# Row-maximum path of the attention reworked: block transpose on the vector engine, DMA into one shift row, and the PSUM banks it frees

A Trainium2 kernel in raw Bass, reviewed for correctness before it was run.

## The reference

~~~python
import numpy as np
import jax
import jax.numpy as jnp
def _softmax(x, axis=-1):
    return jax.nn.softmax(x, axis=axis)
def _gelu(x):
    return jax.nn.gelu(x, approximate=True)
def _silu(x):
    return jax.nn.silu(x)
def _sigmoid(x):
    return jax.nn.sigmoid(x)
def _layernorm(x, axis=-1, eps=1e-05):
    m = jnp.mean(x, axis=axis, keepdims=True)
    v = jnp.var(x, axis=axis, keepdims=True)
    return (x - m) / jnp.sqrt(v + eps)
def _scatter_add(tgt, idx, src, axis=0):
    return tgt.at[idx].add(src)
def _segment_sum(src, seg, n):
    return jax.ops.segment_sum(src, seg, n)
kernel_name = 'mk_xattn_seq_d1_seqx_r2_0a0028'
def setup_inputs(seed: int=0):
    np.random.seed(seed)
    _w = jnp.asarray
    def _rec_inputs():
        import jax
        import jax.numpy as jnp
        _rk = jax.random.key(seed)
        x = -0.0002928 + 1 * jax.random.normal(jax.random.fold_in(_rk, 1), (16, 512, 512), jnp.float32)
        _lenS = 512 - jax.random.randint(jax.random.fold_in(_rk, 7), (16,), 0, max(1, 512 // 4) + 1, jnp.int32)
        _lenS2 = 77 - jax.random.randint(jax.random.fold_in(_rk, 8), (16,), 0, max(1, 77 // 4) + 1, jnp.int32)
        _ctx_1024P = jax.random.normal(jax.random.fold_in(_rk, 11), (16, 16, 512), jnp.float32)
        _ctx_1024c = jax.random.dirichlet(jax.random.fold_in(_rk, 511), 0.3 * jnp.ones((16,), jnp.float32), (16, 77))
        _ctx_1024t = jnp.einsum('bsk,bkd->bsd', _ctx_1024c, _ctx_1024P)
        _ctx_1024t = _ctx_1024t * jax.lax.rsqrt(jnp.mean(jnp.square(_ctx_1024t)) + 1e-12) * 0.953939
        ctx_1024 = -1.39393e-06 + 0.999914 * (_ctx_1024t + 0.3 * jax.random.normal(jax.random.fold_in(_rk, 611), (16, 77, 512), jnp.float32))
        return (x, ctx_1024)
    x, ctx_1024 = _rec_inputs()
    def _L0_xattn_setup():
        import jax, jax.numpy as jnp
        import numpy as np
        D_MODEL = 512
        NUM_HEADS = 16
        D_K = D_MODEL // NUM_HEADS
        def _layer_norm(x, gamma, beta, eps=1e-05):
            mu = jnp.mean(x, axis=-1, keepdims=True)
            var = jnp.mean(jnp.square(x - mu), axis=-1, keepdims=True)
            return (x - mu) * jax.lax.rsqrt(var + eps) * gamma + beta
        key = jax.random.key(seed)
        ks = jax.random.split(key, 12)
        B, S = (2, 1024)
        s = 1.0 / np.sqrt(D_MODEL)
        inp = {'query': jax.random.normal(ks[0], (B, S, D_MODEL), jnp.float32), 'key': jax.random.normal(ks[1], (B, S, D_MODEL), jnp.float32), 'value': jax.random.normal(ks[2], (B, S, D_MODEL), jnp.float32), 'Wq': jax.random.normal(ks[3], (D_MODEL, D_MODEL), jnp.float32) * s, 'bq': jnp.zeros((D_MODEL,), jnp.float32), 'Wk': jax.random.normal(ks[4], (D_MODEL, D_MODEL), jnp.float32) * s, 'bk': jnp.zeros((D_MODEL,), jnp.float32), 'Wv': jax.random.normal(ks[5], (D_MODEL, D_MODEL), jnp.float32) * s, 'bv': jnp.zeros((D_MODEL,), jnp.float32), 'Wo': jax.random.normal(ks[6], (D_MODEL, D_MODEL), jnp.float32) * s, 'bo': jnp.zeros((D_MODEL,), jnp.float32), 'ln_gamma': jnp.ones((D_MODEL,), jnp.float32), 'ln_beta': jnp.zeros((D_MODEL,), jnp.float32)}
        return inp
    _L0_xattn_all = _L0_xattn_setup()
    _L0_xattn_in = {k: v for k, v in _L0_xattn_all.items() if k in ('Wq', 'bq', 'Wk', 'bk', 'Wv', 'bv', 'Wo', 'bo', 'ln_gamma', 'ln_beta')}
    del _L0_xattn_all
    return {'x': x, 'ctx_1024': ctx_1024, 'L0_xattn_Wq': _L0_xattn_in['Wq'], 'L0_xattn_bq': _L0_xattn_in['bq'], 'L0_xattn_Wk': _L0_xattn_in['Wk'], 'L0_xattn_bk': _L0_xattn_in['bk'], 'L0_xattn_Wv': _L0_xattn_in['Wv'], 'L0_xattn_bv': _L0_xattn_in['bv'], 'L0_xattn_Wo': _L0_xattn_in['Wo'], 'L0_xattn_bo': _L0_xattn_in['bo'], 'L0_xattn_ln_gamma': _L0_xattn_in['ln_gamma'], 'L0_xattn_ln_beta': _L0_xattn_in['ln_beta']}
def reference(x, ctx_1024, L0_xattn_Wq, L0_xattn_bq, L0_xattn_Wk, L0_xattn_bk, L0_xattn_Wv, L0_xattn_bv, L0_xattn_Wo, L0_xattn_bo, L0_xattn_ln_gamma, L0_xattn_ln_beta):
    import jax
    import jax.numpy as jnp
    def _L0_xattn_ref(query, key, value, Wq, bq, Wk, bk, Wv, bv, Wo, bo, ln_gamma, ln_beta):
        import jax, jax.numpy as jnp
        import numpy as np
        D_MODEL = 512
        NUM_HEADS = 16
        D_K = D_MODEL // NUM_HEADS
        def _layer_norm(x, gamma, beta, eps=1e-05):
            mu = jnp.mean(x, axis=-1, keepdims=True)
            var = jnp.mean(jnp.square(x - mu), axis=-1, keepdims=True)
            return (x - mu) * jax.lax.rsqrt(var + eps) * gamma + beta
        B, S, _ = query.shape
        def split_heads(x):
            return x.reshape(B, -1, NUM_HEADS, D_K).transpose(0, 2, 1, 3)
        Q = split_heads(query @ Wq + bq)
        K = split_heads(key @ Wk + bk)
        V = split_heads(value @ Wv + bv)
        scores = jnp.einsum('bhqd,bhkd->bhqk', Q, K) / np.sqrt(D_K).astype(np.float32)
        attn = jax.nn.softmax(scores, axis=-1)
        ctx = jnp.einsum('bhqk,bhkd->bhqd', attn, V)
        ctx = ctx.transpose(0, 2, 1, 3).reshape(B, S, D_MODEL)
        out = ctx @ Wo + bo
        return _layer_norm(out + query, ln_gamma, ln_beta)
    x = _L0_xattn_ref(x, ctx_1024, ctx_1024, L0_xattn_Wq, L0_xattn_bq, L0_xattn_Wk, L0_xattn_bk, L0_xattn_Wv, L0_xattn_bv, L0_xattn_Wo, L0_xattn_bo, L0_xattn_ln_gamma, L0_xattn_ln_beta)
    return x
_drawn_inputs = setup_inputs
def setup_inputs(seed=0):
    import zlib
    import numpy as np
    out = dict(_drawn_inputs(seed))
    spreads = {'L0_xattn_bq': (0.0, 0.397),
     'L0_xattn_bk': (0.0, 0.8),
     'L0_xattn_bv': (0.0, 0.1),
     'L0_xattn_bo': (0.0, 0.1),
     'L0_xattn_ln_gamma': (1.0, 0.2),
     'L0_xattn_ln_beta': (0.0, 0.1)}
    factors = {}
    for name, (base, spread) in spreads.items():
        noise = np.random.default_rng([zlib.crc32(name.encode()), seed]).standard_normal(out[name].shape)
        drawn = base * np.exp(spread * noise) if base else spread * noise
        out[name] = jnp.asarray(drawn.astype(out[name].dtype))
    for name, factor in factors.items():
        out[name] = (out[name] * factor).astype(out[name].dtype)
    return out
~~~

## The kernel before

This version passed the check below.

Parts that the change does not touch are left out, as marked.

~~~python
from contextlib import ExitStack
import concourse.bass as bass
from concourse import mybir
F32 = mybir.dt.float32
F32R = mybir.dt.float32r
ALU = mybir.AluOpType
ACT = mybir.ActivationFunctionType
AX_X = mybir.AxisListType.X
P = 128
D = 512
KC = D // P
DK = 32
HC = P // DK
NCH = D // P
HALF = 2 * HC
PAIR = 2 * NCH
EPS = 1e-5
LAG_SPLIT = -4
LAG_LOAD_X = -5
LAG_ROWMAX = 1
LAG_PV = 5
LAG_SCORE = 4
LAG_OUT = 9
LAG_NORM = 10
LAG_SCALE = 11
LAG_STORE = 12
V_FIRST = 4
V_SLOTS = (0, 1, 1, 2, 3, 3)
class Slot:
# ... lines 30 to 37 left out
    def is_first(self):
        return isinstance(self.u, int) and PAIR * self.u + self.k == 0
def at_least(engine, sem, value):
    if not isinstance(value, int) or value > 0:
        engine.wait_ge(sem, value)
def all_at_least(engine, *waits):
    for _, value in waits:
        if not isinstance(value, int):
            engine.compute_val(value)
    for sem, value in waits:
        at_least(engine, sem, value)
def v_tiles(B, S2):
# ... lines 50 to 57 left out
def project_context(nc, a, keep, kh_dram, kl_dram, v_dram, B, S2):
    NK = B * S2
    NT = 3
    N1 = V_FIRST * P
    cuts = [0, N1, N1 + (NK - N1) // 4 * 2, NK]
    tiles_k = [(c, cuts[i], cuts[i + 1]) for c in range(KC) for i in range(NT)]
    tiles_v = v_tiles(B, S2)[:V_FIRST]
    PK = 2 * NT
    CX = 3
    xt, xh, xl, y, wvh, wvl, bv_row = (keep[n] for n in ("xt", "xh", "xl", "y", "wvh", "wvl", "bv_row"))
    xt_in, xh_ready, xl_ready, v_stored, v_summed, v_out, const_pool = (
        keep[n] for n in ("xt_in", "xh_ready", "xl_ready", "v_stored", "v_summed", "v_out", "const_pool"))
    with ExitStack() as ctx:
        def sb(name, shape, dt):
            return ctx.enter_context(nc.sbuf_tensor(name, shape, dt))
        def sem(name):
            return ctx.enter_context(nc.semaphore(name))
        cx = sb("cx", [P, CX, NK], F32)
# ... lines 76 to 81 left out
        pk = [ctx.enter_context(nc.psum_tensor(f"pk{i}", [P, D], F32)) for i in range(PK)]
        pv = [ctx.enter_context(nc.psum_tensor(f"pvv{i}", [P, D], F32)) for i in range(2)]
# ... lines 84 to 94 left out
        with nc.Block() as block:
            @block.sync
            def _(sp):
                def load_xt(n):
                    if n >= 2:
                        sp.wait_ge(xh_ready, n - 1)
                        sp.wait_ge(xl_ready, n - 1)
                    sp.dma_start(xt[:, n % 2, :], a["x_t"][0, P * n:P * (n + 1), :]).then_inc(xt_in[n % 2], 16)
                def by_chunk(w):
                    return w.rearrange("(c p) n -> p c n", p=P)
# ... lines 105 to 110 left out
                sp.dma_start(bk_col[:], a["bk"]).then_inc(biases_in, 16)
                sp.dma_start(keep["bq_col"][:], a["bq"]).then_inc(keep["bq_in"], 16)
                sp.dma_start(bv_row[:], a["bv"].partition_broadcast(P)).then_inc(biases_in, 16)
                sp.dma_start(w_raw[1][:], by_chunk(a["Wv"])).then_inc(wv_in, 16)
                load_xt(0)
# ... lines 116 to 138 left out
            def _(act):
# ... lines 140 to 152 left out
                for kc in range(KC):
# ... lines 154 to 157 left out
                    high(first[3 * kc + 2], kv_high)
                act.wait_ge(biases_in, 32)
                for i in range(PK):
                    k_high(i)
                act.wait_ge(wv_in, 16)
                for kc in range(KC):
                    high(first[3 * KC + kc], kv_high)
                x_high(0)
                x_high(1)
                act.wait_ge(wq_in, 16)
                for i in range(PK, 2 * PK):
                    k_high(i)
# ... lines 170 to 174 left out
            def _(dve):
                def low(i):
                    raw, hi, lo = first[i]
                    dve.wait_ge(kv_high, i + 1)
                    nc.vector.tensor_tensor(lo, raw, hi.bitcast(F32), ALU.subtract).then_inc(kv_low, 1)
                def k_low(i):
                    c, lo, hi = tiles_k[i]
# ... lines 182 to 196 left out
                for i, (r, n) in enumerate(tiles_v):
                    dve.wait_ge(v_summed, i + 1)
                    if i >= 4:
                        dve.wait_ge(v_stored[i % 4], 16 * (i // 4))
                    nc.vector.tensor_tensor(y[0:n, i % 4, :], pv[i % 2][0:n, :], bv_row[0:n, :],
                                            ALU.add).then_inc(v_out, 1)
            @block.gpsimd
            def _(pool):
                ident = keep["ident"]
                nc.gpsimd.memset(ident[:], 0.0).then_inc(const_pool, 1)
                nc.gpsimd.memset(keep["kb0"][:].bitcast(F32), 0.0).then_inc(keep["kb0_zeroed"], 1)
                nc.gpsimd.memset(keep["ones"][:], 1.0)
                nc.gpsimd.memset(keep["minus_half"][:], -0.5)
                pool.wait_ge(const_pool, 1)
                nc.gpsimd.affine_select(out=ident[:], in_=ident[:], compare_op=ALU.not_equal, fill=1.0, base=0,
                                        pattern=[[-1, P]], channel_multiplier=1).then_inc(const_pool, 1)
                def x_low(n):
                    pool.wait_ge(xh_ready, n + 1)
                    nc.gpsimd.tensor_tensor(xl[:, 0, n, :], xt[:, n % 2, :], xh[:, 0, n, :].bitcast(F32),
                                            ALU.subtract).then_inc(xl_ready, 1)
                x_low(0)
                x_low(1)
                for i, (raw, hi, lo) in enumerate(second):
                    pool.wait_ge(q_high, i + 1)
                    nc.gpsimd.tensor_tensor(lo, raw, hi.bitcast(F32), ALU.subtract).then_inc(q_low, 1)
                x_low(2)
                x_low(3)
            @block.tensor
            def _(pe):
                def k_products(i, kc):
# ... lines 227 to 232 left out
                    if kc == KC - 1:
                        last.then_inc(k_summed, 1)
                for kc in range(KC):
                    for i in range(PK):
# ... lines 237 to 244 left out
                for i, (r, m) in enumerate(tiles_v):
                    if i >= 2:
                        pe.wait_ge(v_out, i - 1)
                    v_products(nc, keep, pv[i % 2], cx1, r, m).then_inc(v_summed, 1)
def attend(nc, a, keep, kh_dram, kl_dram, v_dram, out, B, S, S2):
    NG = B * NCH
    QT = S // P
    NM = B * QT
    NS = NM - QT
    assert QT == NCH and B % 2 == 0
    SCALE = float(DK) ** -0.5
    QI = 3 * DK
    KR = QI + HALF
    wqh, wql, woh, wol, bq_col = (keep[n] for n in ("wqh", "wql", "woh", "wol", "bq_col"))
    xt, xh, xl, y, ident, ones, minus_half, bv_row = (
        keep[n] for n in ("xt", "xh", "xl", "y", "ident", "ones", "minus_half", "bv_row"))
    ch, cl = keep["ch"], keep["cl"]
    xt_in, xh_ready, xl_ready, v_stored, v_summed, v_out = (
        keep[n] for n in ("xt_in", "xh_ready", "xl_ready", "v_stored", "v_summed", "v_out"))
    tiles_v = v_tiles(B, S2)
    VT = len(tiles_v)
    assert VT <= V_FIRST + len(V_SLOTS) and max(V_SLOTS) < LAG_PV
# ... lines 267 to 269 left out
    with ExitStack() as ctx:
        def sb(name, shape, dt):
            return ctx.enter_context(nc.sbuf_tensor(name, shape, dt))
        def psum(name):
            return ctx.enter_context(nc.psum_tensor(name, [P, 512], F32))
        def sem(name):
            return ctx.enter_context(nc.semaphore(name))
        qh, ql = (sb(n, [P, 2, 2, S], F32R) for n in ("qh", "ql"))
        z = sb("z", [P, 2, HALF, S], F32R)
        ks = sb("ks", [P, 2, NCH * HC, S2], F32R)
        kb = [keep["kb0"], sb("kb1", [P, NCH, HC * S2], F32R)]
        vb = sb("vb", [P, 2, D], F32)
        nm = sb("nm", [P, 2, QT, HALF], F32)
        prob = sb("prob", [P, HC, S], F32)
        rden = sb("rden", [P, S], F32)
        cx = sb("cxt", [P, 2, S], F32)
        xn = sb("xn", [P, 2, D], F32)
        gamma, beta, bo = (sb(n, [P, D], F32) for n in ("gamma_row", "beta_row", "bo_row"))
        stats = sb("stats", [P, 4, 6], F32)
        mv = sb("mv", [P, 4, 2], F32)
        ve, rstd, nmr = (sb(n, [P, 4, 1], F32) for n in ("ve", "rstd", "nmr"))
        p_q, p_t, p_v, p_d, p_o = (psum(n) for n in ("p_q", "p_t", "p_v", "p_d", "p_o"))
        p_s = [psum(f"p_s{i}") for i in range(2)]
        p_a = [psum("p_a"), p_s[0]]
        xn_in = [sem(f"xn_in{i}") for i in range(2)]
        kb_in = keep["kb_in"]
        ks_in = [sem(f"ks_in{i}") for i in range(2)]
        vb_in = [sem(f"vb_in{i}") for i in range(2)]
        wo_in = [sem(f"wo_in{i}") for i in range(2)]
        z_in = [sem(f"z_in{i}") for i in range(2)]
        stored = [sem(f"stored{i}") for i in range(4)]
        rows_in = sem("rows_in")
        x_last_in = [sem(f"x_last_in{t}") for t in range(QT)]
        q_summed, a_summed, t_done, s_summed, pv_summed, o_summed = (
            sem(n) for n in ("q_summed", "a_summed", "t_done", "s_summed", "pv_summed", "o_summed"))
        wo_high, qh_ready, shift_ready, prob_ready, ch_ready, normed = (
            sem(n) for n in ("wo_high", "qh_ready", "shift_ready", "prob_ready", "ch_ready", "normed"))
        ql_ready, max_ready, rden_ready, cx_ready, y_ready, stats_ready = (
            sem(n) for n in ("ql_ready", "max_ready", "rden_ready", "cx_ready", "y_ready", "stats_ready"))
        mv_ready, ve_ready, nmr_ready, const_dve, y_last_scaled, y_last_done = (
            sem(n) for n in ("mv_ready", "ve_ready", "nmr_ready", "const_dve", "y_last_scaled", "y_last_done"))
        xb_ready, rstd_ready, scaled, y_done, cl_ready, kb1_zeroed, xb_last_ready, wo_low = (
            sem(n) for n in ("xb_ready", "rstd_ready", "scaled", "y_done", "cl_ready", "kb1_zeroed",
                             "xb_last_ready", "wo_low"))
        Z_DMAS, KB_DMAS, KS_DMAS = 3 * HC, HC, 3
        last_banks = [(p_q, ql_ready, NG), (p_a[0], max_ready, NG * QT), (p_t, shift_ready, NG),
                      (p_s[0], prob_ready, NG * HC)]
        x_last = [xt[:, 0, :], xt[:, 1, :], vb[:, B % 2, :], bv_row[:]]
        ON_POOL = 2
        def rows(m):
            if isinstance(m.u, int) and PAIR * m.u + m.k >= NS:
                return x_last[m.k % QT]
# ... lines 322 to 349 left out
        def _(sp):
            def load_kb(b):
# ... lines 352 to 354 left out
                for j in range(HC):
                    sp.dma_start(kb[i][DK * j:DK * (j + 1), :, S2 * j:S2 * (j + 1)].bitcast(F32),
                                 src.rearrange("(c j d) k -> j d c k", j=HC, d=DK)[j]).then_inc(kb_in[i], 16)
            def load_ks(b):
                i = b.k // NCH % 2
                all_at_least(sp, (s_summed, b.over(NCH, -1, NCH * HC)))
                for part, src in enumerate((kh_dram, kl_dram, kh_dram)):
                    sp.dma_start(ks[DK * part:DK * (part + 1), i, :, :].bitcast(F32),
                                 src[b.over(NCH)].rearrange("(h d) k -> d h k", d=DK)).then_inc(ks_in[i], 16)
            def load_v(b):
                i = b.k // NCH % 2
                if isinstance(b.u, int) and b.u == 0:
                    tiles = range(-(-S2 // P) if b.is_first() else VT)
                    for j in range(min(4, len(tiles))):
                        sp.wait_ge(v_stored[j], 16 * len(tiles[j::4]))
                all_at_least(sp, (pv_summed, b.over(NCH, -1, NCH)))
                sp.dma_start(vb[0:S2, i, :], v_dram[b.over(NCH)]).then_inc(vb_in[i], 16)
            def load_xt(n):
                all_at_least(sp, (xh_ready, n.over(1, -1)), (xl_ready, n.over(1, -1)))
                sp.dma_start(xt[:, n.k % 2, :], xt_dram[n.over(1)]).then_inc(xt_in[n.k % 2], 16)
            for n in range(KC, -LAG_LOAD_X):
                load_xt(Slot(0, n))
            def load_wo(kc):
                if kc >= 2:
                    sp.wait_ge(wo_high, kc - 1)
                    sp.wait_ge(wo_low, kc - 1)
                sp.dma_start(xn[:, kc % 2, :], a["Wo"][P * kc:P * (kc + 1), :]).then_inc(wo_in[kc % 2], 16)
            for kc in range(2):
                load_wo(kc)
            def store_v(i):
                r, n = tiles_v[i]
                sp.wait_ge(v_out, i + 1)
                sp.dma_start(v_dram.rearrange("b k d -> (b k) d")[r:r + n, :],
                             y[0:n, i % 4, :]).then_inc(v_stored[i % 4], 16)
            def slot(g):
                if g.k % 2 == 0 and g.back(2).valid(NG):
                    c = g.back(2)
                    i = c.k // 2 % 2
                    all_at_least(sp, (qh_ready, c.over(1, 2)), (ql_ready, c.over(1, 2)),
                                 (s_summed, c.over(2, -1, HALF)))
                    for part, src in enumerate((qh, qh, ql)):
                        for j in range(HC):
                            sp.dma_start(z[DK * part:DK * (part + 1), i, j::HC, :].bitcast(F32),
                                         src[DK * j:DK * (j + 1), i, :, :].bitcast(F32)).then_inc(z_in[i], 16)
                if g.k % NCH == 1 and g.valid(NG):
                    load_ks(g.back(1))
# ... lines 401 to 409 left out
                if m.valid(NS):
                    if m.is_first():
                        sp.wait_ge(wo_low, KC)
                        sp.wait_ge(wo_high, KC)
                    all_at_least(sp, (y_ready, m.over(1, -1)))
                    sp.dma_start(xn[:, m.k % 2, :], x_dram[m.over(1)]).then_inc(xn_in[m.k % 2], 16)
                if last_batch_chunk(g, 1) == NCH - 1:
                    for t in range(QT):
                        if t == 0:
                            sp.wait_ge(xh_ready, NG)
                            sp.wait_ge(xl_ready, NG)
                        if t == 2:
                            sp.wait_ge(pv_summed, NG - NCH)
                        sp.dma_start(x_last[t], x_dram[NS + t]).then_inc(x_last_in[t], 16)
                if g.back(LAG_STORE).valid(NS):
# ... lines 425 to 427 left out
                if g.back(LAG_PV).is_first():
                    for row, src in ((gamma, "ln_gamma"), (beta, "ln_beta"), (bo, "bo")):
                        sp.dma_start(row[:], a[src].partition_broadcast(P)).then_inc(rows_in, 16)
                if g.back(LAG_PV + 1).is_first():
                    load_wo(2)
# ... lines 433 to 448 left out
        def _(pe):
            def project_q(g, kc):
                i, c = g.k // NCH % 2, g.k % NCH
                if kc == 0:
                    if c == 0:
                        pe.wait_ge(xh_ready, g.over(NCH, 1, KC))
                        pe.wait_ge(xl_ready, g.over(NCH, 1, KC))
                    at_least(pe, ql_ready, g.over(1))
                for n, (w, x) in enumerate(((wqh, xh), (wqh, xl), (wql, xh))):
                    last = nc.tensor.matmul(p_q[:], w[:, kc, P * c:P * (c + 1)], x[:, i, kc, :],
                                            start=(kc == 0 and n == 0), stop=(kc == KC - 1 and n == 2))
                if kc == KC - 1:
                    last.then_inc(q_summed, 1)
            def rowmax_scores(g, t):
                if t == 0:
                    pe.wait_ge(qh_ready, g.over(1, 1))
                    if g.k % NCH == 0:
                        pe.wait_ge(kb_in[g.k // NCH % 2], g.over(PAIR, 1, 16 * KB_DMAS))
                if t < 2:
                    at_least(pe, max_ready, g.over(1, -1, QT) + t + 3)
                else:
                    pe.wait_ge(max_ready, g.over(1, 0, QT) + t - 1)
                s = g.back(LAG_SCORE - LAG_ROWMAX)
                if t == 1 and s.valid(NG):
                    pe.wait_ge(prob_ready, s.over(1, 0, HC) + HC - 1)
                nc.tensor.matmul(p_a[t % 2][:, 0:HC * S2], qh[:, g.k // 2 % 2, g.k % 2, P * t:P * (t + 1)],
                                 kb[g.k // NCH % 2][:, g.k % NCH, :], start=True, stop=True).then_inc(a_summed, 1)
            def turn_maxima(g):
                pe.wait_ge(max_ready, g.over(1, 2, QT))
                at_least(pe, shift_ready, g.over(2, 0, 2))
                for t in range(QT):
                    last = nc.tensor.transpose(p_t[0:HALF, P * t:P * (t + 1)], nm[:, g.k // 2 % 2, t, :], ident[:])
                last.then_inc(t_done, 1)
            def scores(g, j):
                i, s, h = g.k // 2 % 2, HC * (g.k % 2) + j, HC * (g.k % NCH) + j
                if j == 0:
                    if g.is_first():
                        pe.wait_ge(const_dve, 1)
                    pe.wait_ge(z_in[i], g.over(4, 1, 16 * Z_DMAS))
                    pe.wait_ge(shift_ready, g.over(1, 1))
                    if g.k % NCH == 0:
                        pe.wait_ge(ks_in[g.k // NCH % 2], g.over(PAIR, 1, 16 * KS_DMAS))
                at_least(pe, prob_ready, g.over(1, 0, HC) + j - 1)
                if j == 0:
                    newest = g.back(LAG_ROWMAX - LAG_SCORE + 1)
                    pe.wait_ge(max_ready, newest.over(1, 1, QT) if newest.valid(NG) else NG * QT)
                nc.tensor.matmul(p_s[j % 2][0:S2, :], ks[0:KR, g.k // NCH % 2, h, :], z[0:KR, i, s, :],
                                 start=True, stop=True).then_inc(s_summed, 1)
            def values(g):
                pe.wait_ge(prob_ready, g.over(1, 1, HC))
                if g.k % NCH == 0:
                    pe.wait_ge(vb_in[g.k // NCH % 2], g.over(PAIR, 1, 16))
                if g.is_first():
                    pe.wait_ge(v_out, VT)
                at_least(pe, cx_ready, g.over(1))
                for j in range(HC):
# ... lines 505 to 507 left out
                for j in range(HC):
                    last = nc.tensor.matmul(p_d[DK * j:DK * (j + 1), :], ones[0:S2, :], prob[0:S2, j, :],
                                            start=True, stop=True)
                last.then_inc(pv_summed, 1)
            def project_out(m, kc):
                i, t = m.k // QT % 2, m.k % QT
                if kc == 0:
                    if m.is_first():
                        pe.wait_ge(wo_high, KC)
                        pe.wait_ge(wo_low, KC)
                    if t == 0:
                        pe.wait_ge(ch_ready, m.over(QT, 1, KC))
                        pe.wait_ge(cl_ready, m.over(QT, 1, KC))
                    at_least(pe, y_ready, m.over(1))
                for n, (x, w) in enumerate(((ch, woh), (ch, wol), (cl, woh))):
                    last = nc.tensor.matmul(p_o[:], x[:, i, kc, P * t:P * (t + 1)], w[:, kc, :],
                                            start=(kc == 0 and n == 0), stop=(kc == KC - 1 and n == 2))
                if kc == KC - 1:
                    last.then_inc(o_summed, 1)
            def project_last(c):
                pe.wait_ge(ch_ready, NG - NCH + c + 1)
                pe.wait_ge(cl_ready, NG - NCH + c + 1)
                steps = [(t, c) for t in range(QT - 1)]
                if c >= NCH - 2:
                    steps += [(QT - 1, kc) for kc in (range(NCH - 1) if c == NCH - 2 else (c,))]
                for t, kc in steps:
# ... lines 534 to 539 left out
                    if kc == KC - 1:
                        last.then_inc(o_summed, 1)
            def slot(g):
                q, r, s, v, o = g, g.back(LAG_ROWMAX), g.back(LAG_SCORE), g.back(LAG_PV), g.back(LAG_OUT)
                if v.valid(NG):
                    values(v)
                if g.k % 2 == 1 and g.back(3).valid(NG):
                    turn_maxima(g.back(3))
                if s.valid(NG):
                    scores(s, 0)
                    scores(s, 1)
                parts = [(project_q, q, kc) for kc in range(KC) if q.valid(NG)]
                parts += [(project_out, o, kc) for kc in range(KC) if o.valid(NS)]
                if len(parts) == 2 * KC:
# ... lines 554 to 566 left out
                for i in v_in_slot(g):
                    pe.wait_ge(v_out, i - 1)
                    r, n = tiles_v[i]
                    v_products(nc, keep, p_vp[i % 2], keep["cx2"], r - V_FIRST * P, n).then_inc(v_summed, 1)
                c = last_batch_chunk(g, LAG_PV + 1)
                if c is not None:
# ... lines 573 to 576 left out
        def _(act):
            def exp(g, j):
                act.wait_ge(s_summed, g.over(1, 0, HC) + j + 1)
                if j == 0:
                    at_least(act, pv_summed, g.over(1))
                nc.scalar.activation(prob[0:S2, j, :], p_s[j % 2][0:S2, :], ACT.Exp, scale=SCALE).then_inc(prob_ready, 1)
            def split_x_high(n):
                i = n.k // KC % 2
                act.wait_ge(xt_in[n.k % 2], n.over(2, 1, 16))
                if n.k % KC == 0:
                    at_least(act, q_summed, n.over(KC, -1, NCH))
                nc.scalar.copy(xh[:, i, n.k % KC, :], xt[:, n.k % 2, :]).then_inc(xh_ready, 1)
            def place_maxima(g, cc):
                i = g.k // 2 % 2
                if cc == 0:
                    act.wait_ge(t_done, g.over(2, 1))
                    at_least(act, s_summed, g.over(2, -1, HALF))
                nc.scalar.copy(z[QI:KR, i, HC * cc:HC * (cc + 1), :],
                               p_t[0:HALF, :].unsqueeze(1).broadcast_to([HALF, HC, S])).then_inc(shift_ready, 1)
            def q_high(g):
                i = g.k // 2 % 2
                act.wait_ge(q_summed, g.over(1, 1))
                at_least(act, a_summed, g.over(1, -3, QT))
                if g.k % 2 == 0:
                    at_least(act, z_in[i], g.over(4, 0, 16 * Z_DMAS))
                nc.scalar.activation(qh[:, i, g.k % 2, :], p_q[:], ACT.Identity,
                                     bias=bq_col[:, g.k % NCH:g.k % NCH + 1]).then_inc(qh_ready, 1)
            def ctx_high(g):
                i = g.k // NCH % 2
                act.wait_ge(cx_ready, g.over(1, 1))
                if g.is_first():
                    act.wait_ge(v_summed, VT)
                if g.k % NCH == 0:
                    at_least(act, o_summed, g.over(NCH, -1, QT))
                nc.scalar.copy(ch[:, i, g.k % NCH, :], cx[:, g.k % 2, :]).then_inc(ch_ready, 1)
            def normalize(m):
                i = m.k % 4
                act.wait_ge(nmr_ready, m.over(1, 1))
                nc.scalar.activation(rows(m), rows(m), ACT.Identity, bias=nmr[:, i, :],
                                     scale=rstd[:, i, :]).then_inc(normed, 1)
            def split_wo_high(kc):
                act.wait_ge(wo_in[kc % 2], 16 * (kc // 2 + 1))
                act.wait_ge(v_summed, VT)
                nc.scalar.copy(keep["woh"][:, kc, :], xn[:, kc % 2, :]).then_inc(wo_high, 1)
            act.wait_ge(keep["bq_in"], 16)
            def is_short(g):
                return not g.back(LAG_OUT).valid(NS) or not g.valid(NG)
            def leaves_maxima(g):
                return is_short(g) or not g.back(-1).valid(NG)
            def slot(g):
                s, v, m, n = g.back(LAG_SCORE), g.back(LAG_PV), g.back(LAG_NORM), g.back(LAG_SPLIT)
                turn = g.k % 2 == 1 and g.back(3).valid(NG)
                short = is_short(g)
                late_maxima = g.k % 2 == 0 and g.back(4).valid(NG) and leaves_maxima(g.back(1))
                if s.valid(NG):
                    exp(s, 0)
                    exp(s, 1)
                if n.valid(NG):
                    split_x_high(n)
                if s.valid(NG):
                    exp(s, 2)
                if s.valid(NG) and short:
                    exp(s, 3)
                if turn and short:
                    place_maxima(g.back(3), 0)
                if late_maxima:
                    place_maxima(g.back(4), 1)
                if g.valid(NG):
                    q_high(g)
                if s.valid(NG) and not short:
                    exp(s, 3)
                if turn and not short:
                    place_maxima(g.back(3), 0)
                if v.valid(NG):
                    ctx_high(v)
                if m.valid(NS):
                    normalize(m)
                if turn and not leaves_maxima(g):
                    place_maxima(g.back(3), 1)
                for kc in wo_in_slot(g):
                    split_wo_high(kc)
            run(act, slot)
            for m in range(NG + LAG_PV - LAG_NORM, NS + ON_POOL):
                normalize(Slot(0, m))
        @block.vector
        def _(dve):
            for i in range(2):
                for hf in range(2):
                    last = nc.vector.tensor_copy(ks[QI:KR, i, HALF * hf:HALF * (hf + 1), :],
                                                 ident[0:HALF, 0:HALF].unsqueeze(2).broadcast_to([HALF, HALF, S2]))
            last.then_inc(const_dve, 1)
            dve.wait_ge(keep["bq_in"], 16)
            def add_residual(m):
                i = m.k % 4
                dve.wait_ge(o_summed, m.over(1, 1))
                dve.wait_ge(xb_ready, m.over(1, 1))
                at_least(dve, stored[i], m.over(4, 0, 16))
                nc.vector.tensor_tensor(y[:, i, :], p_o[:], xn[:, m.k % 2, :], ALU.add).then_inc(y_ready, 1)
                dve.wait_ge(y_ready, m.over(1, 1))
                nc.vector.bn_stats(stats[:, i, :], y[:, i, :]).then_inc(stats_ready, 1)
            def invert_sums(g):
                dve.wait_ge(pv_summed, g.over(1, 1))
                nc.vector.reciprocal(rden[:], p_d[:]).then_inc(rden_ready, 1)
            def variance(m):
                i = m.k % 4
                nc.vector.bn_aggr(mv[:, i, :], stats[:, i, :]).then_inc(mv_ready, 1)
                dve.wait_ge(mv_ready, m.over(1, 1))
                nc.vector.tensor_scalar(ve[:, i, :], mv[:, i, 1:2], EPS, None, ALU.add).then_inc(ve_ready, 1)
            def divide(g):
                i = g.k % 2
                dve.wait_ge(rden_ready, g.over(1, 1))
                at_least(dve, ch_ready, g.over(1, -1))
                at_least(dve, cl_ready, g.over(1, -1))
                nc.vector.tensor_tensor(cx[:, i, :], p_v[:], rden[:], ALU.mult).then_inc(cx_ready, 1)
            def mean_over_std(m):
                i = m.k % 4
# ... lines 693 to 695 left out
            def q_low(g):
                i = g.k // 2 % 2
                dve.wait_ge(qh_ready, g.over(1, 1))
                if g.k % 2 == 0:
                    at_least(dve, z_in[i], g.over(4, 0, 16 * Z_DMAS))
                nc.vector.scalar_tensor_tensor(
                    out=ql[:, i, g.k % 2, :], in0=p_q[:], scalar=bq_col[:, g.k % NCH:g.k % NCH + 1],
                    in1=qh[:, i, g.k % 2, :].bitcast(F32), op0=ALU.add, op1=ALU.subtract).then_inc(ql_ready, 1)
            def row_maxima(g, t):
                i = g.k // 2 % 2
                dve.wait_ge(a_summed, g.over(1, 0, QT) + t + 1)
                if t == 0 and g.k % 2 == 0:
                    at_least(dve, t_done, g.over(2, -1))
                nc.vector.tensor_reduce(nm[:, i, t, HC * (g.k % 2):HC * (g.k % 2 + 1)],
                                        p_a[t % 2][:, 0:HC * S2].rearrange("p (h k) -> p h k", k=S2),
                                        AX_X, ALU.max, negate=True).then_inc(max_ready, 1)
            def slot(g):
                r, v, m = g.back(LAG_ROWMAX), g.back(LAG_PV), g.back(LAG_NORM)
                if m.valid(NS):
                    add_residual(m)
                    dve.wait_ge(stats_ready, m.over(1, 1))
                if v.valid(NG):
                    invert_sums(v)
# ... lines 719 to 729 left out
                    q_low(g)
                if r.valid(NG):
                    row_maxima(r, 2)
                    row_maxima(r, 3)
                if g.valid(NG) and spread:
                    q_low(g)
                if m.valid(NS):
                    mean_over_std(m)
                for i in v_in_slot(g):
                    dve.wait_ge(v_summed, i + 1)
                    dve.wait_ge(v_stored[i % 4], 16 * (i // 4))
                    n = tiles_v[i][1]
                    nc.vector.tensor_tensor(y[0:n, i % 4, :], p_vp[i % 2][0:n, :], bv_row[0:n, :],
                                            ALU.add).then_inc(v_out, 1)
            run(dve, slot)
            def add_last(t):
                dve.wait_ge(o_summed, NS + t + 1)
                dve.wait_ge(xb_last_ready, t + 1)
                nc.vector.tensor_tensor(x_last[t], last_banks[t][0][:], x_last[t], ALU.add).then_inc(y_ready, 1)
                dve.wait_ge(y_ready, NS + t + 1)
                nc.vector.bn_stats(stats[:, t, :], x_last[t]).then_inc(stats_ready, 1)
                dve.wait_ge(stats_ready, NS + t + 1)
                variance(Slot(0, NS + t))
# ... lines 753 to 775 left out
        @block.gpsimd
        def _(pool):
            nc.gpsimd.memset(kb[1][:].bitcast(F32), 0.0).then_inc(kb1_zeroed, 1)
            def split_x_low(n):
                i = n.k // KC % 2
                pool.wait_ge(xh_ready, n.over(1, 1))
                nc.gpsimd.tensor_tensor(xl[:, i, n.k % KC, :], xt[:, n.k % 2, :],
                                        xh[:, i, n.k % KC, :].bitcast(F32), ALU.subtract).then_inc(xl_ready, 1)
# ... lines 784 to 806 left out
            def slot(g):
# ... lines 808 to 822 left out
                for kc in wo_in_slot(g):
                    pool.wait_ge(wo_high, kc + 1)
                    nc.gpsimd.tensor_tensor(keep["wol"][:, kc, :], xn[:, kc % 2, :],
                                            keep["woh"][:, kc, :].bitcast(F32), ALU.subtract).then_inc(wo_low, 1)
# ... lines 827 to 841 left out
def xattn(nc, a, out):
    B, S, _ = a["x"].shape
    S2 = a["ctx_t"].shape[1] // B
    kh_dram = nc.dram_tensor("k_high", (D, B * S2), F32, kind="Internal").ap()
    kl_dram = nc.dram_tensor("k_low", (D, B * S2), F32, kind="Internal").ap()
    v_dram = nc.dram_tensor("v_all", (B, S2, D), F32, kind="Internal").ap()
    with ExitStack() as ctx:
        keep = {n: ctx.enter_context(nc.sbuf_tensor(n, [P, KC, D], F32R)) for n in ("wqh", "wql", "woh", "wol")}
        for n, shape, dt in (("bq_col", [P, KC], F32),
                             ("xt", [P, 2, S], F32),
                             ("xh", [P, 2, KC, S], F32R),
                             ("xl", [P, 2, KC, S], F32R),
                             ("y", [P, 4, D], F32),
                             ("kb0", [P, NCH, HC * S2], F32R),
                             ("bv_row", [P, D], F32),
                             ("ident", [P, P], F32), ("ones", [P, DK], F32), ("minus_half", [P, 1], F32)):
            keep[n] = ctx.enter_context(nc.sbuf_tensor(n, shape, dt))
        keep["wvh"], keep["wvl"] = keep["woh"], keep["wol"]
        n2, part = B * S2 - V_FIRST * P, 2 * KC * S
        assert n2 <= 2 * S
        for n in ("ch", "cl"):
            buffer = ctx.enter_context(nc.sbuf_tensor(n, [P, part], F32R))
            keep[n] = buffer[:].rearrange("p (b c s) -> p b c s", b=2, c=KC)
            keep.setdefault("cx2", []).append(buffer[:, 0:KC * n2].rearrange("p (c n) -> p c n", c=KC))
        for n in ("bq_in", "xh_ready", "xl_ready", "const_pool", "kb0_zeroed", "v_summed", "v_out"):
            keep[n] = ctx.enter_context(nc.semaphore(n))
        for n, count in (("xt_in", 2), ("v_stored", 4), ("kb_in", 2)):
            keep[n] = [ctx.enter_context(nc.semaphore(f"{n}{i}")) for i in range(count)]
        project_context(nc, a, keep, kh_dram, kl_dram, v_dram.rearrange("b k d -> (b k) d"), B, S2)
        attend(nc, a, keep, kh_dram, kl_dram, v_dram, out, B, S, S2)
def kernel(**inputs):
# ... lines 873 to 884 left out
    a = {n: nc.dram_tensor(f"in_{n}", v.shape, mybir.dt.from_np(v.dtype), kind="ExternalInput").ap()
         for n, v in arrays.items()}
    out = nc.dram_tensor("out_0_dram", x.shape, F32, kind="ExternalOutput").ap()
# ... lines 888 to 891 left out
~~~

## The change

The change takes the turning of the softmax row maxima off the tensor and scalar engines. The vector engine collects the negated maxima of eight heads in a zero-padded `[P, QT, 32]` tile and turns it with one 32×32 block transpose. Four small DMAs then lay the result as a single row 96 of `z`, against a row of ones in `ks`, so the score contraction shrinks from 104 rows to 97. The bank `p_t` is freed, so `p_a` gets two banks of its own and the waits that shared `p_s[0]` go away.

~~~diff
--- before.py
+++ after.py
@@ -64,10 +64,10 @@
     tiles_v = v_tiles(B, S2)[:V_FIRST]
     PK = 2 * NT
     CX = 3
     xt, xh, xl, y, wvh, wvl, bv_row = (keep[n] for n in ("xt", "xh", "xl", "y", "wvh", "wvl", "bv_row"))
-    xt_in, xh_ready, xl_ready, v_stored, v_summed, v_out, const_pool = (
-        keep[n] for n in ("xt_in", "xh_ready", "xl_ready", "v_stored", "v_summed", "v_out", "const_pool"))
+    xt_in, xh_ready, xl_ready, v_stored, v_summed, v_out = (
+        keep[n] for n in ("xt_in", "xh_ready", "xl_ready", "v_stored", "v_summed", "v_out"))
     with ExitStack() as ctx:
         def sb(name, shape, dt):
             return ctx.enter_context(nc.sbuf_tensor(name, shape, dt))
         def sem(name):
@@ -201,16 +201,11 @@
                     nc.vector.tensor_tensor(y[0:n, i % 4, :], pv[i % 2][0:n, :], bv_row[0:n, :],
                                             ALU.add).then_inc(v_out, 1)
             @block.gpsimd
             def _(pool):
-                ident = keep["ident"]
-                nc.gpsimd.memset(ident[:], 0.0).then_inc(const_pool, 1)
                 nc.gpsimd.memset(keep["kb0"][:].bitcast(F32), 0.0).then_inc(keep["kb0_zeroed"], 1)
                 nc.gpsimd.memset(keep["ones"][:], 1.0)
                 nc.gpsimd.memset(keep["minus_half"][:], -0.5)
-                pool.wait_ge(const_pool, 1)
-                nc.gpsimd.affine_select(out=ident[:], in_=ident[:], compare_op=ALU.not_equal, fill=1.0, base=0,
-                                        pattern=[[-1, P]], channel_multiplier=1).then_inc(const_pool, 1)
                 def x_low(n):
                     pool.wait_ge(xh_ready, n + 1)
                     nc.gpsimd.tensor_tensor(xl[:, 0, n, :], xt[:, n % 2, :], xh[:, 0, n, :].bitcast(F32),
                                             ALU.subtract).then_inc(xl_ready, 1)
@@ -253,12 +248,12 @@
     NS = NM - QT
     assert QT == NCH and B % 2 == 0
     SCALE = float(DK) ** -0.5
     QI = 3 * DK
-    KR = QI + HALF
+    KR = QI + 1
     wqh, wql, woh, wol, bq_col = (keep[n] for n in ("wqh", "wql", "woh", "wol", "bq_col"))
-    xt, xh, xl, y, ident, ones, minus_half, bv_row = (
-        keep[n] for n in ("xt", "xh", "xl", "y", "ident", "ones", "minus_half", "bv_row"))
+    xt, xh, xl, y, ones, minus_half, bv_row = (
+        keep[n] for n in ("xt", "xh", "xl", "y", "ones", "minus_half", "bv_row"))
     ch, cl = keep["ch"], keep["cl"]
     xt_in, xh_ready, xl_ready, v_stored, v_summed, v_out = (
         keep[n] for n in ("xt_in", "xh_ready", "xl_ready", "v_stored", "v_summed", "v_out"))
     tiles_v = v_tiles(B, S2)
@@ -278,42 +273,44 @@
         z = sb("z", [P, 2, HALF, S], F32R)
         ks = sb("ks", [P, 2, NCH * HC, S2], F32R)
         kb = [keep["kb0"], sb("kb1", [P, NCH, HC * S2], F32R)]
         vb = sb("vb", [P, 2, D], F32)
-        nm = sb("nm", [P, 2, QT, HALF], F32)
+        nm, nmt = sb("nm", [P, QT, DK], F32), sb("nmt", [P, 2, QT, DK], F32)
         prob = sb("prob", [P, HC, S], F32)
         rden = sb("rden", [P, S], F32)
         cx = sb("cxt", [P, 2, S], F32)
         xn = sb("xn", [P, 2, D], F32)
         gamma, beta, bo = (sb(n, [P, D], F32) for n in ("gamma_row", "beta_row", "bo_row"))
         stats = sb("stats", [P, 4, 6], F32)
         mv = sb("mv", [P, 4, 2], F32)
         ve, rstd, nmr = (sb(n, [P, 4, 1], F32) for n in ("ve", "rstd", "nmr"))
-        p_q, p_t, p_v, p_d, p_o = (psum(n) for n in ("p_q", "p_t", "p_v", "p_d", "p_o"))
+        p_q, p_v, p_d, p_o = (psum(n) for n in ("p_q", "p_v", "p_d", "p_o"))
         p_s = [psum(f"p_s{i}") for i in range(2)]
-        p_a = [psum("p_a"), p_s[0]]
+        p_a = [psum(f"p_a{i}") for i in range(2)]
         xn_in = [sem(f"xn_in{i}") for i in range(2)]
         kb_in = keep["kb_in"]
         ks_in = [sem(f"ks_in{i}") for i in range(2)]
         vb_in = [sem(f"vb_in{i}") for i in range(2)]
         wo_in = [sem(f"wo_in{i}") for i in range(2)]
         z_in = [sem(f"z_in{i}") for i in range(2)]
+        mx_in = [sem(f"mx_in{i}") for i in range(2)]
         stored = [sem(f"stored{i}") for i in range(4)]
         rows_in = sem("rows_in")
         x_last_in = [sem(f"x_last_in{t}") for t in range(QT)]
-        q_summed, a_summed, t_done, s_summed, pv_summed, o_summed = (
-            sem(n) for n in ("q_summed", "a_summed", "t_done", "s_summed", "pv_summed", "o_summed"))
-        wo_high, qh_ready, shift_ready, prob_ready, ch_ready, normed = (
-            sem(n) for n in ("wo_high", "qh_ready", "shift_ready", "prob_ready", "ch_ready", "normed"))
+        q_summed, a_summed, s_summed, pv_summed, o_summed = (
+            sem(n) for n in ("q_summed", "a_summed", "s_summed", "pv_summed", "o_summed"))
+        wo_high, qh_ready, prob_ready, ch_ready, normed = (
+            sem(n) for n in ("wo_high", "qh_ready", "prob_ready", "ch_ready", "normed"))
+        max_turned = sem("max_turned")
         ql_ready, max_ready, rden_ready, cx_ready, y_ready, stats_ready = (
             sem(n) for n in ("ql_ready", "max_ready", "rden_ready", "cx_ready", "y_ready", "stats_ready"))
         mv_ready, ve_ready, nmr_ready, const_dve, y_last_scaled, y_last_done = (
             sem(n) for n in ("mv_ready", "ve_ready", "nmr_ready", "const_dve", "y_last_scaled", "y_last_done"))
         xb_ready, rstd_ready, scaled, y_done, cl_ready, kb1_zeroed, xb_last_ready, wo_low = (
             sem(n) for n in ("xb_ready", "rstd_ready", "scaled", "y_done", "cl_ready", "kb1_zeroed",
                              "xb_last_ready", "wo_low"))
-        Z_DMAS, KB_DMAS, KS_DMAS = 3 * HC, HC, 3
-        last_banks = [(p_q, ql_ready, NG), (p_a[0], max_ready, NG * QT), (p_t, shift_ready, NG),
+        Z_DMAS, KB_DMAS, KS_DMAS, MX_DMAS = 3 * HC, HC, 3, P // DK
+        last_banks = [(p_q, ql_ready, NG), (p_a[0], max_ready, NG * QT), (p_a[1], max_ready, NG * QT),
                       (p_s[0], prob_ready, NG * HC)]
         x_last = [xt[:, 0, :], xt[:, 1, :], vb[:, B % 2, :], bv_row[:]]
         ON_POOL = 2
         def rows(m):
@@ -385,9 +382,17 @@
                 r, n = tiles_v[i]
                 sp.wait_ge(v_out, i + 1)
                 sp.dma_start(v_dram.rearrange("b k d -> (b k) d")[r:r + n, :],
                              y[0:n, i % 4, :]).then_inc(v_stored[i % 4], 16)
+            def load_maxima(c):
+                i = c.k // 2 % 2
+                all_at_least(sp, (max_turned, c.over(2, 1)))
+                row = z[QI:KR, i, :, :].bitcast(F32).rearrange("o s (t b r) -> o s t b r", t=QT, r=DK)
+                for b in range(P // DK):
+                    sp.dma_start(row[:, :, :, b, :], nmt[DK * b:DK * b + HALF, i, :, :]).then_inc(mx_in[i], 16)
             def slot(g):
+                if g.k % 2 == 1 and g.back(3).valid(NG):
+                    load_maxima(g.back(3))
                 if g.k % 2 == 0 and g.back(2).valid(NG):
                     c = g.back(2)
                     i = c.k // 2 % 2
                     all_at_least(sp, (qh_ready, c.over(1, 2)), (ql_ready, c.over(1, 2)),
@@ -467,32 +472,20 @@
                 if t < 2:
                     at_least(pe, max_ready, g.over(1, -1, QT) + t + 3)
                 else:
                     pe.wait_ge(max_ready, g.over(1, 0, QT) + t - 1)
-                s = g.back(LAG_SCORE - LAG_ROWMAX)
-                if t == 1 and s.valid(NG):
-                    pe.wait_ge(prob_ready, s.over(1, 0, HC) + HC - 1)
                 nc.tensor.matmul(p_a[t % 2][:, 0:HC * S2], qh[:, g.k // 2 % 2, g.k % 2, P * t:P * (t + 1)],
                                  kb[g.k // NCH % 2][:, g.k % NCH, :], start=True, stop=True).then_inc(a_summed, 1)
-            def turn_maxima(g):
-                pe.wait_ge(max_ready, g.over(1, 2, QT))
-                at_least(pe, shift_ready, g.over(2, 0, 2))
-                for t in range(QT):
-                    last = nc.tensor.transpose(p_t[0:HALF, P * t:P * (t + 1)], nm[:, g.k // 2 % 2, t, :], ident[:])
-                last.then_inc(t_done, 1)
             def scores(g, j):
                 i, s, h = g.k // 2 % 2, HC * (g.k % 2) + j, HC * (g.k % NCH) + j
                 if j == 0:
                     if g.is_first():
-                        pe.wait_ge(const_dve, 1)
+                        pe.wait_ge(const_dve, 2)
                     pe.wait_ge(z_in[i], g.over(4, 1, 16 * Z_DMAS))
-                    pe.wait_ge(shift_ready, g.over(1, 1))
+                    pe.wait_ge(mx_in[i], g.over(4, 1, 16 * MX_DMAS))
                     if g.k % NCH == 0:
                         pe.wait_ge(ks_in[g.k // NCH % 2], g.over(PAIR, 1, 16 * KS_DMAS))
                 at_least(pe, prob_ready, g.over(1, 0, HC) + j - 1)
-                if j == 0:
-                    newest = g.back(LAG_ROWMAX - LAG_SCORE + 1)
-                    pe.wait_ge(max_ready, newest.over(1, 1, QT) if newest.valid(NG) else NG * QT)
                 nc.tensor.matmul(p_s[j % 2][0:S2, :], ks[0:KR, g.k // NCH % 2, h, :], z[0:KR, i, s, :],
                                  start=True, stop=True).then_inc(s_summed, 1)
             def values(g):
                 pe.wait_ge(prob_ready, g.over(1, 1, HC))
@@ -542,10 +535,8 @@
             def slot(g):
                 q, r, s, v, o = g, g.back(LAG_ROWMAX), g.back(LAG_SCORE), g.back(LAG_PV), g.back(LAG_OUT)
                 if v.valid(NG):
                     values(v)
-                if g.k % 2 == 1 and g.back(3).valid(NG):
-                    turn_maxima(g.back(3))
                 if s.valid(NG):
                     scores(s, 0)
                     scores(s, 1)
                 parts = [(project_q, q, kc) for kc in range(KC) if q.valid(NG)]
@@ -585,15 +576,8 @@
                 act.wait_ge(xt_in[n.k % 2], n.over(2, 1, 16))
                 if n.k % KC == 0:
                     at_least(act, q_summed, n.over(KC, -1, NCH))
                 nc.scalar.copy(xh[:, i, n.k % KC, :], xt[:, n.k % 2, :]).then_inc(xh_ready, 1)
-            def place_maxima(g, cc):
-                i = g.k // 2 % 2
-                if cc == 0:
-                    act.wait_ge(t_done, g.over(2, 1))
-                    at_least(act, s_summed, g.over(2, -1, HALF))
-                nc.scalar.copy(z[QI:KR, i, HC * cc:HC * (cc + 1), :],
-                               p_t[0:HALF, :].unsqueeze(1).broadcast_to([HALF, HC, S])).then_inc(shift_ready, 1)
             def q_high(g):
                 i = g.k // 2 % 2
                 act.wait_ge(q_summed, g.over(1, 1))
                 at_least(act, a_summed, g.over(1, -3, QT))
@@ -620,15 +604,11 @@
                 nc.scalar.copy(keep["woh"][:, kc, :], xn[:, kc % 2, :]).then_inc(wo_high, 1)
             act.wait_ge(keep["bq_in"], 16)
             def is_short(g):
                 return not g.back(LAG_OUT).valid(NS) or not g.valid(NG)
-            def leaves_maxima(g):
-                return is_short(g) or not g.back(-1).valid(NG)
             def slot(g):
                 s, v, m, n = g.back(LAG_SCORE), g.back(LAG_PV), g.back(LAG_NORM), g.back(LAG_SPLIT)
-                turn = g.k % 2 == 1 and g.back(3).valid(NG)
                 short = is_short(g)
-                late_maxima = g.k % 2 == 0 and g.back(4).valid(NG) and leaves_maxima(g.back(1))
                 if s.valid(NG):
                     exp(s, 0)
                     exp(s, 1)
                 if n.valid(NG):
@@ -636,36 +616,26 @@
                 if s.valid(NG):
                     exp(s, 2)
                 if s.valid(NG) and short:
                     exp(s, 3)
-                if turn and short:
-                    place_maxima(g.back(3), 0)
-                if late_maxima:
-                    place_maxima(g.back(4), 1)
                 if g.valid(NG):
                     q_high(g)
                 if s.valid(NG) and not short:
                     exp(s, 3)
-                if turn and not short:
-                    place_maxima(g.back(3), 0)
                 if v.valid(NG):
                     ctx_high(v)
                 if m.valid(NS):
                     normalize(m)
-                if turn and not leaves_maxima(g):
-                    place_maxima(g.back(3), 1)
                 for kc in wo_in_slot(g):
                     split_wo_high(kc)
             run(act, slot)
             for m in range(NG + LAG_PV - LAG_NORM, NS + ON_POOL):
                 normalize(Slot(0, m))
         @block.vector
         def _(dve):
-            for i in range(2):
-                for hf in range(2):
-                    last = nc.vector.tensor_copy(ks[QI:KR, i, HALF * hf:HALF * (hf + 1), :],
-                                                 ident[0:HALF, 0:HALF].unsqueeze(2).broadcast_to([HALF, HALF, S2]))
-            last.then_inc(const_dve, 1)
+            nc.vector.memset(nm[:], 0.0).then_inc(const_dve, 1)
+            nc.vector.memset(ks[QI:KR, :, :, :].bitcast(F32), 1.0).then_inc(const_dve, 1)
+            dve.wait_ge(const_dve, 2)
             dve.wait_ge(keep["bq_in"], 16)
             def add_residual(m):
                 i = m.k % 4
                 dve.wait_ge(o_summed, m.over(1, 1))
@@ -701,15 +671,19 @@
                 nc.vector.scalar_tensor_tensor(
                     out=ql[:, i, g.k % 2, :], in0=p_q[:], scalar=bq_col[:, g.k % NCH:g.k % NCH + 1],
                     in1=qh[:, i, g.k % 2, :].bitcast(F32), op0=ALU.add, op1=ALU.subtract).then_inc(ql_ready, 1)
             def row_maxima(g, t):
-                i = g.k // 2 % 2
                 dve.wait_ge(a_summed, g.over(1, 0, QT) + t + 1)
                 if t == 0 and g.k % 2 == 0:
-                    at_least(dve, t_done, g.over(2, -1))
-                nc.vector.tensor_reduce(nm[:, i, t, HC * (g.k % 2):HC * (g.k % 2 + 1)],
+                    at_least(dve, max_turned, g.over(2, -1))
+                nc.vector.tensor_reduce(nm[:, t, HC * (g.k % 2):HC * (g.k % 2 + 1)],
                                         p_a[t % 2][:, 0:HC * S2].rearrange("p (h k) -> p h k", k=S2),
                                         AX_X, ALU.max, negate=True).then_inc(max_ready, 1)
+            def turn_maxima(g):
+                i = g.k // 2 % 2
+                dve.wait_ge(max_ready, g.over(1, 1, QT))
+                at_least(dve, mx_in[i], g.over(4, 0, 16 * MX_DMAS))
+                nc.vector.transpose(nmt[:, i, :, :], nm[:]).then_inc(max_turned, 1)
             def slot(g):
                 r, v, m = g.back(LAG_ROWMAX), g.back(LAG_PV), g.back(LAG_NORM)
                 if m.valid(NS):
                     add_residual(m)
@@ -732,8 +706,10 @@
                     row_maxima(r, 2)
                     row_maxima(r, 3)
                 if g.valid(NG) and spread:
                     q_low(g)
+                if r.valid(NG) and r.k % 2 == 1:
+                    turn_maxima(r)
                 if m.valid(NS):
                     mean_over_std(m)
                 for i in v_in_slot(g):
                     dve.wait_ge(v_summed, i + 1)
@@ -853,18 +829,18 @@
                              ("xl", [P, 2, KC, S], F32R),
                              ("y", [P, 4, D], F32),
                              ("kb0", [P, NCH, HC * S2], F32R),
                              ("bv_row", [P, D], F32),
-                             ("ident", [P, P], F32), ("ones", [P, DK], F32), ("minus_half", [P, 1], F32)):
+                             ("ones", [P, DK], F32), ("minus_half", [P, 1], F32)):
             keep[n] = ctx.enter_context(nc.sbuf_tensor(n, shape, dt))
         keep["wvh"], keep["wvl"] = keep["woh"], keep["wol"]
         n2, part = B * S2 - V_FIRST * P, 2 * KC * S
         assert n2 <= 2 * S
         for n in ("ch", "cl"):
             buffer = ctx.enter_context(nc.sbuf_tensor(n, [P, part], F32R))
             keep[n] = buffer[:].rearrange("p (b c s) -> p b c s", b=2, c=KC)
             keep.setdefault("cx2", []).append(buffer[:, 0:KC * n2].rearrange("p (c n) -> p c n", c=KC))
-        for n in ("bq_in", "xh_ready", "xl_ready", "const_pool", "kb0_zeroed", "v_summed", "v_out"):
+        for n in ("bq_in", "xh_ready", "xl_ready", "kb0_zeroed", "v_summed", "v_out"):
             keep[n] = ctx.enter_context(nc.semaphore(n))
         for n, count in (("xt_in", 2), ("v_stored", 4), ("kb_in", 2)):
             keep[n] = [ctx.enter_context(nc.semaphore(f"{n}{i}")) for i in range(count)]
         project_context(nc, a, keep, kh_dram, kl_dram, v_dram.rearrange("b k d -> (b k) d"), B, S2)
~~~

## The check

The check is the build for the chip, then a run in the instruction-level simulator with its race detector on. The run must end, and the outputs must be finite and agree with the reference within bounds. The ways it can end:

A. it passes
B. a data race: two accesses to the same memory (SBUF, PSUM or DRAM) that nothing orders, a PSUM bank conflict among them
C. a semaphore race: a wait that different increments can meet, or an increment or clear that is not ordered with a wait and can change what the wait sees
D. deadlock or hang: instructions wait on each other for ever, whether the build finds the cycle, the simulator stops, or the run times out
E. NaN or inf turns up in an output or on the way
F. wrong values: finite, but they differ from the reference by more than the check allows
G. a read of memory that was never written or still holds another tile's data, or an access out of bounds
H. the build refuses the kernel: no space, an operand or instruction that the hardware rules do not allow, or a check of the builder such as low-precision accumulation
I. the chip stops the program with an error

## The review, before the run

**Layout.** The transpose turns each 32×32 block in place, as the Trainium skill's VectorE page describes. So `nmt[32b+h, i, t, r]` is `nm[32b+r, t, h]`, head h of query 128t+32b+r. `row` is split `(t b r)` with r=32, so the DMA puts it at exactly that query, with s = h = HC·(g%2)+j, the index `scores` uses. Row 96 of `ks` is 1.0 for every head. Raw fp32 in an F32R row only perturbs a shift common to all keys, so it is harmless.

**`z` row 96.** `load_maxima(c)` has no `s_summed` wait of its own. SP reaches it in slot c+3, after slot c+2 waited `(s_summed, c.over(2, -1, HALF))` for the same pair and buffer. Safe. Readers wait `mx_in[i]` at (g//4+1)·64, and four DMAs of 16 give 64 per pair. The next pair on that semaphore is issued only after those scores finished, so the counts cannot mix.

**`nmt`.** Two buffers. The write waits `mx_in[i]` ≥ 64·(g//4), so pair n−2 has been read. SP waits `max_turned` ≥ c//2+1 before reading. Safe.

**PSUM.** p_q, p_v, p_d, p_o, two p_s and two p_a make eight banks. `p_a[0]` and `p_a[1]` are guarded by `max_ready` at 4(g−1)+t+3 and 4g+t−1, both correct. `p_s` is guarded by `prob_ready`. Dropping the cross waits is right now that no bank is shared. `last_banks` uses `p_a[1]` after `max_ready` = NG·QT, also right.

**Deadlock.** `turn_maxima` runs in vector slot c+2, the DMA in SP slot c+3, the scores in PE slot c+4. Nothing in vector slot c+2 needs an SP slot at or beyond c+3. No cycle found.

**Space.** The visible tensors come to about 212,040 bytes per partition, with padding on top, against about 212,992 usable. Tight, but it fits.

**Build rules.** The destination is `[1,8,4,32]` and the source `[8,4,32]`. Without the unit dimension both are three dimensions in the same order. A strict shape check, or a restriction on 3-D transpose operands, would refuse it; no line shown settles this.

**`nm`, the least trusted place.** It used to be `[P, 2, QT, HALF]`, two buffers by pair. Now it is `[P, QT, DK]`, one buffer. The reuse guard in `row_maxima` is still `at_least(dve, max_turned, g.over(2, -1))`. Elsewhere `over(n, -1)` guards double buffers (`cx`, `ch`), while the single `prob` uses `g.over(1)`. For pair n this wait asks for n−1 turned pairs, but a single buffer needs n.

At g=2 the value is 2//2−1 = 0, so `at_least` emits nothing. In vector slot 2 `turn_maxima` reads all of `nm`. In slot 3 `row_maxima(2, 0)` overwrites columns 0 to 3 of tile 0.

The other wait there is `a_summed` ≥ 9. PE's `rowmax_scores(2, 0)` knows only `max_ready` ≥ 7, `qh_ready` ≥ 3 and perhaps `ql_ready` ≥ 3. All of those precede the transpose. `add_residual`, whose own-engine waits would cover the gap, starts at slot 10.

So the transpose's read and the next reduction's write are ordered only by position in the vector queue. In-order execution would still produce the right values. This code does not otherwise rely on the queue: it waits on its own `y_ready`, `mv_ready`, `rden_ready`, and now `const_dve` 2 between the memset of `nm` and the first reduction. A race detector that wants completion before reuse will report this pair. One that accepts program order for write-after-read will not.

**Other initialisation.** `nm` is zeroed in full before use, and rows above 96 of `z` and `ks` are no longer read.

Chances: A 34%, B 50%, C 1%, D 2%, E 1%, F 3%, G 1%, H 7%, I 1%.

Forecast: B

## The result

The version failed with a data race.

~~~text
RaceCondition: Single-core race (core 0)
WRITE(nm) without proper synchronization with prior op READ(nm) which is DVE instruction #49, but this WRITE is only synchronized with DVE instructions through #48.
Prior Instruction I-4154 : DVE StreamTranspose wait:S[max_ready]>=8 out=[dt.float32@nmt_set:[[256, 128], [1, 128]]] in=[dt.float32@nm_set:[[128, 128], [1, 128]]]  update:S[max_turned]++1
Current Instruction I-4159 : DVE TensorReduce wait:S[a_summed]>=9 out=[dt.float32@nm_set:[[128, 128], [1, 4]]] in=[dt.float32@p_a0_set:[[512, 128], [77, 4], [1, 77]]] op=AluOpType.max axis=AxisListType.X negate=True  update:S[max_ready]++1
~~~

## The repair

A later version passed the same check. Against the failing version:

~~~diff
--- before.py
+++ after.py
@@ -668,19 +668,19 @@
                 dve.wait_ge(qh_ready, g.over(1, 1))
                 if g.k % 2 == 0:
                     at_least(dve, z_in[i], g.over(4, 0, 16 * Z_DMAS))
                 nc.vector.scalar_tensor_tensor(
                     out=ql[:, i, g.k % 2, :], in0=p_q[:], scalar=bq_col[:, g.k % NCH:g.k % NCH + 1],
                     in1=qh[:, i, g.k % 2, :].bitcast(F32), op0=ALU.add, op1=ALU.subtract).then_inc(ql_ready, 1)
             def row_maxima(g, t):
                 dve.wait_ge(a_summed, g.over(1, 0, QT) + t + 1)
                 if t == 0 and g.k % 2 == 0:
-                    at_least(dve, max_turned, g.over(2, -1))
+                    at_least(dve, max_turned, g.over(2))
                 nc.vector.tensor_reduce(nm[:, t, HC * (g.k % 2):HC * (g.k % 2 + 1)],
                                         p_a[t % 2][:, 0:HC * S2].rearrange("p (h k) -> p h k", k=S2),
                                         AX_X, ALU.max, negate=True).then_inc(max_ready, 1)
             def turn_maxima(g):
                 i = g.k // 2 % 2
                 dve.wait_ge(max_ready, g.over(1, 1, QT))
                 at_least(dve, mx_in[i], g.over(4, 0, 16 * MX_DMAS))
                 nc.vector.transpose(nmt[:, i, :, :], nm[:]).then_inc(max_turned, 1)
             def slot(g):
~~~

## Why

**The lines.** The change turns `nm` from `[P, 2, QT, HALF]`, two buffers chosen by `i = g.k // 2 % 2`, into `[P, QT, DK]`, one buffer. The guard before its reuse kept its old amount:

`at_least(dve, max_turned, g.over(2, -1))`

Only the semaphore name was replaced, `t_done` by `max_turned`. With two buffers the amount was right: pair n overwrites the buffer of pair n−2, so n−1 turned pairs are enough. With one buffer, pair n overwrites pair n−1, so n turned pairs are needed.

**The message, counted out.** The body of `over` is left out above. The values in the message fit (index // first argument + second) × third, with defaults of 0 and 1.

- The transpose waits for `max_ready` ≥ 8. `turn_maxima` asks for `g.over(1, 1, QT)`, which is (1+1)·4 at g=1. This is the turn of pair 0, made in vector slot 2 because `LAG_ROWMAX` is 1. It reads all 128 elements of `nm` in each partition.
- The reduction waits for `a_summed` ≥ 9. `row_maxima` asks for `g.over(1, 0, QT) + t + 1`, which is 2·4+0+1 at g=2, t=0. It runs in vector slot 3 and writes the first four elements of `nm`.
- At g=2 the guard is 2//2 − 1 = 0. `at_least` emits no wait for an integer 0, so this reduction does not wait for the transpose's `max_turned` increment.

The wait on `a_summed` does not carry the order either. The ninth increment comes from `rowmax_scores(2, 0)`. That call asks for `max_ready` ≥ 4+0+3 = 7 and `qh_ready` ≥ 3. An earlier `ql_ready` wait in `project_q` could reach only as far as `q_low(2)`. All of these can be met before the transpose finishes.

The transpose is DVE instruction #49, and the reduction is known to follow only through #48. The known order stops one instruction short of the transpose. Only its place in the vector queue keeps the reduction behind the transpose, and the detector does not accept that as ordering.

**The repair.** One line changes: `g.over(2, -1)` becomes `g.over(2)`. At g=2 the wait is for 1, the increment the transpose of pair 0 makes when it completes. For pair n it is n. `max_turned` is incremented only by that transpose, once per pair, so count n means every earlier turn has finished reading `nm`.

The guard runs only at `t == 0` of an even g. The other reductions of the pair follow it on the same engine, so they are covered too. At g=0 the value is 0 and no wait is needed. The wait names the reader's own completion, so it cures the race and does not merely quiet the check. The transpose comes earlier in the same queue, so no cycle is added, and the repaired version passed.

**What has nothing to do with it.** The repair leaves the following as they were:

- the `mx_in` counts and `load_maxima`;
- the two `p_a` banks and the removed `prob_ready` and `max_ready` cross waits;
- the 97-row contraction and the memsets of `nm` and `ks`;
- the operand shapes of `nc.vector.transpose`.

All of these passed with the repaired version.

**Not settled.** The report names one pair of instructions. Whether later pairs raced as well is not shown. Own-engine waits in `add_residual` (on `y_ready`) may have ordered those by chance. Which instruction is #48 is not shown either. Restoring a two-buffer `nm` with the old guard should also order the accesses, if the extra 512 bytes per partition fit in SBUF (not run).

## On a chip

Harm on a chip is doubtful and not settled by what is shown: the Trainium skill's PSUM page calls the VectorE queue strict FIFO, so the transpose starts reading before the reduction writes, and the values would probably be right. The skill's VectorE page, "VectorE: DVE Perf Modes", measures stale data for a same-engine read-after-write with no semaphore, but gives no measurement for the write-after-read here.

## The review in hindsight

The review was right in both letter and place. The deciding step was to compare the new shape of `nm` with the unchanged amount in its guard: "For pair n this wait asks for n−1 turned pairs, but a single buffer needs n." It then put in g=2, got 0, saw that `at_least` emits nothing, and followed `a_summed` ≥ 9 back through the tensor engine to show that no other wait reached the transpose. The message names that same transpose and that same `a_summed` ≥ 9.

There is one small flaw. "In-order execution would still produce the right values" is stated flatly, while nothing shown measures a same-engine write-after-read.

The review names only `add_residual`, from slot 10, as having own-engine waits that would cover the gap. The two instructions reported, in slots 2 and 3, lie before it, so the forecast did not depend on this.

## What to carry to other kernels

When a change alters the number of buffers of a tensor, recompute every reuse guard on it: with k buffers and rounds counted from 0, round n needs n−k+1 earlier rounds fully read, so going from two buffers to one raises each guard by one round's increments. Put the first reusing round into the formula as a number, and check whether the helper drops a wait of zero. When the reader moves onto the vector engine, where the writer is, still wait on the reader's completion, because this race detector does not count place in the vector queue as order.
